# A change to a kernel

A Trainium2 kernel in raw Bass. Each change is traced through the code before it is run; then its result is given, and at the end why.

## The inputs

The reference program's inputs, by name, type and shape:

~~~text
x: float32 [8, 128, 256]
ctx_2048: float32 [8, 128, 256]
L0_xattn_ssm_kernel: float32 [16, 256]
L0_xattn_D: float32 [16]
L0_ffn_wq_gate: int32 [704, 256]
L0_ffn_s_gate: float32 [704]
L0_ffn_wq_up: int32 [704, 256]
L0_ffn_s_up: float32 [704]
L0_ffn_wq_down: int32 [256, 704]
L0_ffn_s_down: float32 [256]
~~~

## The kernel

This version passes the check below.

~~~python
from contextlib import ExitStack
import concourse.bass as bass
from concourse import mybir
F32 = mybir.dt.float32
F32R = mybir.dt.float32r
F16 = mybir.dt.float16
I32 = mybir.dt.int32
ALU = mybir.AluOpType
ACT = mybir.ActivationFunctionType
P = 128
B, H, C, L = 8, 16, 8, 256
HID = 704
ZERO_POINT = 128.0
EPS = 1e-5
HALVES = L // P
EXT = C + C // 2
PAIRS = C * (C // 2) + C // 2
COLS = B * PAIRS
TILE_HEADS = P // (B * C)
BLOCK_HEADS = 2 * TILE_HEADS
TILES = H // TILE_HEADS
BLOCKS = H // BLOCK_HEADS
ROWS = 2 * P
CHUNKS = -(-HID // P)
WARM_UP = 20
CHANNEL = B * TILE_HEADS
SPARE = 3 * CHANNEL
BACK = 4 * P + SPARE
CROSS = BACK + 3 * (P + SPARE)
TERMS = CROSS + P
SLOT_AT = [0, P, 2 * P, 3 * P, BACK, BACK + P + SPARE, BACK + 2 * (P + SPARE), CROSS]
def view(ap, offset, dims):
    return bass.AP(ap.tensor, ap.offset + offset, [list(ap.ap[0])] + [list(d) for d in dims])
def chunk_size(t):
    return min(P, HID - t * P)
def build(nc, x, ctx_ext, taps, skip, wg_t, s_gate, wu_t, s_up, wd_t, s_down, taps_pad, out):
    with ExitStack() as ctx:
        def sb(name, shape, dt=F32):
            return ctx.enter_context(nc.sbuf_tensor(name, shape, dt))
        def sem(name):
            return ctx.enter_context(nc.semaphore(name))
        x_sb = sb("x_sb", [P, TILES, L])
        k_ext = sb("k_ext", [P, H, HALVES, EXT * B])
        products = sb("products", [P, H, HALVES * COLS])
        windows = sb("windows", [P, BLOCK_HEADS, L])
        toeplitz = sb("toeplitz", [P, BLOCK_HEADS, L])
        taps_sb = sb("taps_sb", [H, P + L])
        skip_all = sb("skip_all", [P, H])
        anti = sb("anti", [P, P])
        skip_sb = sb("skip_sb", [H, 1])
        ident = sb("ident", [P, P])
        zeros = sb("zeros", [P, 2 * P], F16)
        q_rows = sb("q_rows", [P, 2, L])
        q_ext = sb("q_ext", [P, 2, TILE_HEADS * HALVES * EXT * B])
        terms = sb("terms", [P, 2, HALVES * TERMS])
        ident16 = sb("ident16", [P, P], F16)
        f_rows = sb("f_rows", [P, 2, L])
        f_row_parts = sb("f_row_parts", [P, 2, 2, L], F16)
        f_parts = sb("f_parts", [P, 2, HALVES, ROWS], F16)
        stats_q = sb("stats_q", [P, TILES, 6])
        moments_q = sb("moments_q", [P, TILES, 2])
        variance_q = sb("variance_q", [P, TILES])
        rstd_q = sb("rstd_q", [P, TILES])
        stats_f = sb("stats_f", [P, 2, 6])
        moments_f = sb("moments_f", [P, 2, 2])
        variance_f = sb("variance_f", [P, 2])
        rstd_f = sb("rstd_f", [P, 2])
        minus_half = sb("minus_half", [P, TILES])
        wg_int = sb("wg_int", [P, HALVES, HID], I32)
        wu_int = sb("wu_int", [P, HALVES, HID], I32)
        wd_int = sb("wd_int", [P, CHUNKS, L], I32)
        wg = sb("wg", [P, HALVES, HID], F16)
        wu = sb("wu", [P, HALVES, HID], F16)
        wd = sb("wd", [P, CHUNKS, L], F32R)
        sg_sb = sb("sg_sb", [P, CHUNKS])
        su_sb = sb("su_sb", [P, CHUNKS])
        sd_sb = sb("sd_sb", [P, L])
        gate_act = sb("gate_act", [P, CHUNKS, ROWS])
        hidden = sb("hidden", [P, CHUNKS, ROWS])
        h_hi = sb("h_hi", [P, CHUNKS, ROWS], F32R)
        h_lo = sb("h_lo", [P, CHUNKS, ROWS], F32R)
        ffn_out = sb("ffn_out", [P, 2, L])
        BANK = 512
        conv = [ctx.enter_context(nc.psum_tensor(f"conv{n}", [P, 2 * BANK], F32)) for n in range(2)]
        HALF0 = BANK - COLS
        turn = ctx.enter_context(nc.psum_tensor("turn", [P, BANK], F32))
        turn16 = turn[:, :].bitcast(F16).rearrange("p (n c l) -> p n c l", n=4, c=HALVES)[:, 0:2]
        gate_up = [ctx.enter_context(nc.psum_tensor(f"gate_up{n}", [P, 2, ROWS], F32)) for n in range(2)]
        down = ctx.enter_context(nc.psum_tensor("down", [P, 2, L], F32))
        taps_loaded = sem("taps_loaded")
        taps_ready = sem("taps_ready")
        taps_stored = sem("taps_stored")
        windows_loaded = [sem("window0_loaded"), sem("windows_loaded")]
        skip_loaded = sem("skip_loaded")
        windows_ready = sem("windows_ready")
        toeplitz_loaded = [sem(f"toeplitz_loaded{s}") for s in range(BLOCK_HEADS)]
        x0_loaded, x_loaded = sem("x0_loaded"), sem("x_loaded")
        k_loaded = [sem("k_head0_loaded"), sem("k_block0_loaded"), sem("k_block1_loaded"), sem("k_loaded")]
        w_loaded = [sem("wg_loaded"), sem("wu_loaded"), sem("wd_loaded")]
        w_ready = sem("w_ready")
        zeros_ready = sem("zeros_ready")
        ident_zeroed, ident_ready, anti_ready = sem("ident_zeroed"), sem("ident_ready"), sem("anti_ready")
        first_made = sem("first_made")
        made = sem("made")
        conv_done = sem("conv_done")
        half_ready = sem("half_ready")
        q_stats = sem("q_stats")
        q_moments = sem("q_moments")
        q_variance = sem("q_variance")
        q_rstd = sem("q_rstd")
        q_normed = sem("q_normed")
        q_turned = sem("q_turned")
        q_ready = sem("q_ready")
        terms_ready = sem("terms_ready")
        summed = sem("summed")
        x1_steps = sem("x1_steps")
        f_rstd = sem("f_rstd")
        f_steps = sem("f_steps")
        f_normed = sem("f_normed")
        f_turned = sem("f_turned")
        f_ready = sem("f_ready")
        gate_up_done = sem("gate_up_done")
        gate_act_ready = sem("gate_act_ready")
        hidden_ready = sem("hidden_ready")
        h_hi_ready = sem("h_hi_ready")
        h_lo_ready = sem("h_lo_ready")
        chunk_down = sem("chunk_down")
        waited = sem("waited")
        out_scaled = sem("out_scaled")
        out_ready = sem("out_ready")
        out_stored = sem("out_stored")
        credited = (chunk_down, hidden_ready, h_lo_ready, out_ready, out_scaled)
        def wait(eng, semaphore, per_block, block, offset):
            credit = 1 if semaphore in credited else 0
            if not isinstance(block, int) or per_block * block + offset > 0:
                eng.wait_ge(semaphore, block * per_block + (offset + credit))
        def wait_place(eng, semaphore, per_block, block, offset):
            wait(eng, semaphore, per_block, block, offset if isinstance(block, int) else max(offset, 0))
        def multiply_pairs(eng, n, done):
            k = k_ext[:, bass.ds(n, 1)]
            o = products[:, bass.ds(n, 1)]
            eng.tensor_tensor(
                view(o, 0, [[COLS, HALVES], [C * B, 4], [1, C * B]]),
                view(k, 0, [[EXT * B, HALVES], [0, 4], [1, C * B]]),
                view(k, 0, [[EXT * B, HALVES], [B, 4], [1, C * B]]), ALU.mult)
            eng.tensor_tensor(
                view(o, 4 * C * B, [[COLS, HALVES], [1, 4 * B]]),
                view(k, 0, [[EXT * B, HALVES], [1, 4 * B]]),
                view(k, 4 * B, [[EXT * B, HALVES], [1, 4 * B]]), ALU.mult).then_inc(done, 1)
        def subtract_high(eng, i, t):
            m = chunk_size(t)
            wait(eng, h_hi_ready, CHUNKS, i, t + 1)
            wait_place(eng, chunk_down, CHUNKS, i, t + 1 - CHUNKS)
            eng.tensor_tensor(h_lo[0:m, t, :], hidden[0:m, t, :], h_hi[0:m, t, :],
                              ALU.subtract).then_inc(h_lo_ready, 1)
        def add_ffn(eng, i, r):
            x1 = x_sb[:, bass.ds(i * 2 + r, 1), :]
            wait(eng, out_scaled, 2, i, r + 1)
            eng.tensor_tensor(x1, x1, ffn_out[:, r:r + 1, :], ALU.add).then_inc(out_ready, 1)
        def gate_up_of(i, t):
            if isinstance(i, int) and i == BLOCKS - 1 and t >= 2:
                n, half = divmod(t - 2, 2)
                return conv[n][:, half * BANK:(half + 1) * BANK].rearrange("p (n l) -> p n l", n=2)
            return gate_up[t % 2][:, :, :]
        block = ctx.enter_context(nc.Block())
        @block.sync
        def _(sp):
            def load_toeplitz(i, s):
                src = bass.AP(taps_pad.tensor, (i * BLOCK_HEADS + s) * (P + L) + 1, [[1, P], [1, L]])
                sp.dma_start(toeplitz[:, s, :], src).then_inc(toeplitz_loaded[s], 16)
            def store(i, r):
                wait(sp, out_ready, 2, i, r + 1)
                sp.dma_start(out_at(i, r), x_at(i, r)).then_inc(out_stored, 16)
            def out_at(i, r):
                return out[bass.ds((i * 2 + r) * P, P), :]
            def x_at(i, r):
                return x_sb[:, bass.ds(i * 2 + r, 1), :]
            sp.dma_start(k_ext[:, 0:1], ctx_ext[:, 0:1]).then_inc(k_loaded[0], 16)
            sp.dma_start(skip_all[:, :], skip.rearrange("h a -> (h a)").partition_broadcast(P)).then_inc(skip_loaded, 16)
            sp.dma_start(k_ext[:, 1:BLOCK_HEADS], ctx_ext[:, 1:BLOCK_HEADS]).then_inc(k_loaded[1], 16)
            sp.dma_start(windows[:, 1:, :],
                         bass.AP(taps.tensor, P + L + 1, [[1, P], [P + L, BLOCK_HEADS - 1], [1, L]]))\
                .then_inc(windows_loaded[1], 16)
            sp.dma_start(taps_sb[:, :], taps).then_inc(taps_loaded, 16)
            sp.dma_start(skip_sb[:, :], skip).then_inc(taps_loaded, 16)
            heads = slice(BLOCK_HEADS, 2 * BLOCK_HEADS)
            sp.dma_start(k_ext[:, heads], ctx_ext[:, heads]).then_inc(k_loaded[2], 16)
            sp.dma_start(x_sb[:, 2:TILES, :], x[ROWS:, :].rearrange("(t p) l -> p t l", p=P)).then_inc(x_loaded, 16)
            sp.wait_ge(taps_ready, 1)
            sp.dma_start(taps_pad, taps_sb[:, :]).then_inc(taps_stored, 16)
            sp.wait_ge(taps_stored, 16)
            for s in range(BLOCK_HEADS):
                load_toeplitz(1, s)
            sp.dma_start(wg_int[:, :, :], wg_t.rearrange("(c p) n -> p c n", p=P)).then_inc(w_loaded[0], 16)
            sp.dma_start(wu_int[:, :, :], wu_t.rearrange("(c p) n -> p c n", p=P)).then_inc(w_loaded[1], 16)
            heads = slice(2 * BLOCK_HEADS, H)
            sp.dma_start(k_ext[:, heads], ctx_ext[:, heads]).then_inc(k_loaded[3], 16)
            full = (CHUNKS - 1) * P
            sp.dma_start(wd_int[:, 0:CHUNKS - 1, :],
                         wd_t[0:full, :].rearrange("(t p) n -> p t n", p=P)).then_inc(w_loaded[2], 16)
            sp.dma_start(wd_int[0:HID - full, CHUNKS - 1, :], wd_t[full:HID, :]).then_inc(w_loaded[2], 16)
            sp.dma_start(sg_sb[:, :], s_gate).then_inc(w_loaded[2], 16)
            sp.dma_start(su_sb[:, :], s_up).then_inc(w_loaded[2], 16)
            sp.dma_start(sd_sb[:, :], s_down.partition_broadcast(P)).then_inc(w_loaded[2], 16)
            def reload(i):
                for s in range(BLOCK_HEADS):
                    wait(sp, conv_done, BLOCK_HEADS, i, s + 1)
                    load_toeplitz(i + 1, s)
            with sp.Fori(1, BLOCKS - 1) as i:
                reload(i)
                store(i - 1, 0)
                store(i - 1, 1)
            for i in range(BLOCKS - 2, BLOCKS):
                store(i, 0)
                store(i, 1)
            sp.wait_ge(out_stored, 16 * TILES)
        @block.gpsimd
        def _(pool):
            for semaphore in credited:
                pool.sem_inc(semaphore, 1)
            nc.gpsimd.memset(minus_half[:, :], -0.5).then_inc(half_ready, 1)
            nc.gpsimd.memset(ident[:, :], 0.0).then_inc(ident_zeroed, 1)
            nc.gpsimd.memset(anti[:, :], 0.0).then_inc(ident_zeroed, 1)
            pool.wait_ge(half_ready, 1)
            pool.wait_ge(ident_zeroed, 2)
            nc.gpsimd.affine_select(out=anti[:, :], in_=anti[:, :], compare_op=ALU.not_equal, fill=1.0,
                                    base=1 - P, pattern=[[1, P]], channel_multiplier=1).then_inc(anti_ready, 1)
            nc.gpsimd.affine_select(out=ident[:, :], in_=ident[:, :], compare_op=ALU.not_equal, fill=1.0,
                                    base=0, pattern=[[-1, P]], channel_multiplier=1).then_inc(ident_ready, 1)
            pool.wait_ge(ident_ready, 1)
            nc.gpsimd.tensor_copy(ident16[:, :], ident[:, :]).then_inc(ident_ready, 1)
            def root(base, power, result, done):
                nc.gpsimd.tensor_tensor(result, base, power, ALU.pow).then_inc(done, 1)
            def root_q(tiles, count):
                pool.wait_ge(q_variance, count)
                root(variance_q[:, tiles], minus_half[:, tiles], rstd_q[:, tiles], q_rstd)
            def root_f(i, r):
                wait(pool, x1_steps, 8, i, 4 * r + 4)
                wait(pool, f_normed, 2, i, r - 1)
                root(variance_f[:, r:r + 1], minus_half[:, 0:1], rstd_f[:, r:r + 1], f_rstd)
            def low_hidden(i, t):
                subtract_high(nc.gpsimd, i, t)
            def make(n):
                multiply_pairs(nc.gpsimd, n, made)
            def step(i):
                n = BLOCK_HEADS * i + BLOCK_HEADS
                low_hidden(i - 1, 0)
                make(n)
                low_hidden(i - 1, 1)
                make(n + 1)
                root_f(i, 0)
                low_hidden(i - 1, 2)
                low_hidden(i - 1, 3)
                root_f(i, 1)
                low_hidden(i - 1, 4)
                make(n + 2)
                low_hidden(i - 1, 5)
                make(n + 3)
                add_ffn(nc.gpsimd, i - 1, 0)
                add_ffn(nc.gpsimd, i - 1, 1)
            def last_step(i):
                low_hidden(i - 1, 0)
                root_f(i, 0)
                low_hidden(i - 1, 1)
                root_f(i, 1)
                for t in range(2, CHUNKS):
                    low_hidden(i - 1, t)
                add_ffn(nc.gpsimd, i - 1, 0)
                add_ffn(nc.gpsimd, i - 1, 1)
            root_q(slice(0, 2), 1)
            pool.wait_ge(k_loaded[1], 16)
            make(2)
            make(3)
            pool.wait_ge(k_loaded[2], 16)
            make(4)
            make(5)
            root_f(0, 0)
            root_q(slice(2, 4), 2)
            make(6)
            root_f(0, 1)
            root_q(slice(4, TILES), 3)
            make(7)
            pool.wait_ge(k_loaded[3], 16)
            with pool.Fori(1, BLOCKS - 1) as i:
                step(i)
            last_step(BLOCKS - 1)
        @block.scalar
        def _(act):
            def evict_q(i, r):
                wait(act, q_turned, 2, i, r + 1)
                wait(act, terms_ready, BLOCK_HEADS, i, 2 * r + 2 - BLOCK_HEADS)
                o, src = q_ext[:, r, :], turn[:, :]
                half, head = EXT * B, HALVES * EXT * B
                nc.scalar.activation(
                    view(o, 0, [[head, TILE_HEADS], [half, HALVES], [1, C * B]]),
                    view(src, 0, [[1, TILE_HEADS], [P, HALVES], [TILE_HEADS, C * B]]), ACT.Copy)
                nc.scalar.activation(
                    view(o, C * B, [[head, TILE_HEADS], [half, HALVES], [1, 4 * B]]),
                    view(src, 0, [[1, TILE_HEADS], [P, HALVES], [TILE_HEADS, 4 * B]]),
                    ACT.Copy).then_inc(q_ready, 1)
            def evict_f(i, r):
                wait(act, f_turned, 2, i, r + 1)
                nc.scalar.activation(f_parts[:, :, :, r * P:(r + 1) * P], turn16, ACT.Copy).then_inc(f_ready, 1)
            def gate(i, t):
                m = chunk_size(t)
                wait(act, gate_up_done, CHUNKS, i, t + 1)
                wait_place(act, hidden_ready, CHUNKS, i, t + 1 - CHUNKS)
                nc.scalar.activation(gate_act[0:m, t, :], gate_up_of(i, t)[0:m, 0, :], ACT.Silu,
                                     scale=sg_sb[0:m, t:t + 1]).then_inc(gate_act_ready, 1)
            def hidden_high(i, t):
                m = chunk_size(t)
                wait(act, hidden_ready, CHUNKS, i, t + 1)
                wait_place(act, chunk_down, CHUNKS, i, t + 1 - CHUNKS)
                nc.scalar.activation(h_hi[0:m, t, :], hidden[0:m, t, :], ACT.Copy).then_inc(h_hi_ready, 1)
            def convert(weights, integers):
                return nc.scalar.activation(weights, integers, ACT.Copy, bias=-ZERO_POINT)
            def convert_gate_up():
                act.wait_ge(w_loaded[0], 16)
                convert(wg[:, :, :], wg_int[:, :, :])
                act.wait_ge(w_loaded[1], 16)
                convert(wu[:, :, :], wu_int[:, :, :]).then_inc(w_ready, 1)
            def convert_down():
                act.wait_ge(w_loaded[2], 5 * 16)
                convert(wd[:, 0:CHUNKS - 1, :], wd_int[:, 0:CHUNKS - 1, :])
                m = chunk_size(CHUNKS - 1)
                convert(wd[0:m, CHUNKS - 1, :], wd_int[0:m, CHUNKS - 1, :]).then_inc(w_ready, 1)
            def step(i, current, following):
                if current:
                    evict_q(i, 1)
                for t in range(CHUNKS - 1):
                    gate(i - 1, t)
                    hidden_high(i - 1, t)
                gate(i - 1, CHUNKS - 1)
                if current:
                    evict_f(i, 0)
                hidden_high(i - 1, CHUNKS - 1)
                if current:
                    evict_f(i, 1)
                if following:
                    evict_q(i + 1, 0)
            def last_ffn(i):
                gate(i, 0)
                for t in range(1, CHUNKS):
                    gate(i, t)
                    hidden_high(i, t - 1)
                hidden_high(i, CHUNKS - 1)
            act.dma_start(windows[:, 0, :], bass.AP(taps.tensor, 1, [[1, P], [1, L]])).then_inc(windows_loaded[0], 16)
            act.dma_start(x_sb[:, 0:2, :], x[0:ROWS, :].rearrange("(t p) l -> p t l", p=P)).then_inc(x0_loaded, 16)
            nc.scalar.preload_act_table(ACT.Silu)
            evict_q(0, 0)
            evict_q(0, 1)
            convert_gate_up()
            evict_f(0, 0)
            evict_f(0, 1)
            evict_q(1, 0)
            convert_down()
            with act.Fori(1, BLOCKS - 1) as i:
                step(i, True, True)
            step(BLOCKS - 1, True, False)
            last_ffn(BLOCKS - 1)
        @block.vector
        def _(dve):
            dve.memset(zeros[:, :], 0.0).then_inc(zeros_ready, 1)
            def first_window(s):
                dve.scalar_tensor_tensor(out=windows[:, s, 0:P], in0=anti[:, :], scalar=skip_all[:, s:s + 1],
                                         in1=windows[:, s, 0:P], op0=ALU.mult, op1=ALU.add).then_inc(windows_ready, 1)
            def tile_of(i, r):
                return x_sb[:, bass.ds(i * 2 + r, 1), :].rearrange("p t l -> p (t l)")
            def variances_q(tiles, count):
                for t in tiles:
                    last = dve.bn_stats(stats_q[:, t, :], x_sb[:, t, :])
                last.then_inc(q_stats, 1)
                dve.wait_ge(q_stats, count)
                for t in tiles:
                    last = dve.bn_aggr(moments_q[:, t, :], stats_q[:, t, :])
                last.then_inc(q_moments, 1)
                dve.wait_ge(q_moments, count)
                dve.tensor_scalar(variance_q[:, tiles[0]:tiles[-1] + 1],
                                  view(moments_q[:, tiles[0], :], 1, [[2, len(tiles)]]), EPS, None,
                                  ALU.add).then_inc(q_variance, 1)
            def norm_q(i, r):
                tile = bass.ds(i * 2 + r, 1)
                wait(dve, q_turned, 2, i, r - 1)
                dve.tensor_scalar(q_rows[:, r, :], tile_of(i, r),
                                  moments_q[:, tile, 0:1].rearrange("p t c -> p (t c)"), rstd_q[:, tile],
                                  ALU.subtract, ALU.mult).then_inc(q_normed, 1)
            def wait_apart(semaphore, per_block, i, offset):
                wait(dve, semaphore, per_block, i, offset)
                dve.sem_inc(waited, 1)
            def add_attention(i, r):
                x1 = tile_of(i, r)
                wait(dve, summed, 2, i, r + 1)
                dve.tensor_tensor(x1, x1, turn[:, 0:L], ALU.add).then_inc(x1_steps, 1)
                wait_apart(x1_steps, 8, i, 4 * r + 1)
                dve.bn_stats(stats_f[:, r, :], x1).then_inc(x1_steps, 1)
                wait_apart(x1_steps, 8, i, 4 * r + 2)
                dve.bn_aggr(moments_f[:, r, :], stats_f[:, r, :]).then_inc(x1_steps, 1)
                wait(dve, x1_steps, 8, i, 4 * r + 3)
                dve.tensor_scalar(variance_f[:, r:r + 1], moments_f[:, r, 1:2], EPS, None,
                                  ALU.add).then_inc(x1_steps, 1)
            def norm_f(i, r):
                wait(dve, f_rstd, 2, i, r + 1)
                dve.tensor_scalar(f_rows[:, r, :], tile_of(i, r), moments_f[:, r, 0:1], rstd_f[:, r:r + 1],
                                  ALU.subtract, ALU.mult).then_inc(f_steps, 1)
                wait(dve, f_steps, 4, i, 2 * r + 1)
                wait(dve, f_turned, 2, i, r - 1)
                dve.tensor_copy(f_row_parts[:, r, 0, :], f_rows[:, r, :]).then_inc(f_steps, 1)
                wait(dve, f_steps, 4, i, 2 * r + 2)
                dve.tensor_tensor(f_row_parts[:, r, 1, :], f_rows[:, r, :], f_row_parts[:, r, 0, :],
                                  ALU.subtract).then_inc(f_normed, 1)
            def multiply_terms(i, s):
                r, h = s // TILE_HEADS, s % TILE_HEADS
                wait(dve, conv_done, BLOCK_HEADS, i, s + 1)
                if h == 0:
                    wait(dve, q_ready, 2, i, r + 1)
                    wait(dve, summed, 2, i, r - 1)
                y = conv[s % 2][:, :]
                q = q_ext[:, r, :]
                z = terms[:, r, :]
                half = EXT * B
                q0 = h * HALVES * half
                to = TILE_HEADS
                dve.tensor_tensor(view(z, h, [[TERMS, HALVES], [P, 4], [to, C * B]]),
                                  view(y, HALF0, [[COLS, HALVES], [C * B, 4], [1, C * B]]),
                                  view(q, q0, [[half, HALVES], [B, 4], [1, C * B]]), ALU.mult)
                dve.tensor_tensor(view(z, h + BACK + CHANNEL,
                                       [[TERMS, HALVES], [P + SPARE + CHANNEL, 3], [to, C * B]]),
                                  view(y, HALF0 + C * B, [[COLS, HALVES], [C * B, 3], [1, C * B]]),
                                  view(q, q0, [[half, HALVES], [0, 3], [1, C * B]]), ALU.mult)
                dve.tensor_tensor(view(z, h + BACK - 2 * CHANNEL,
                                       [[TERMS, HALVES], [P + SPARE + CHANNEL, 3], [to, 3 * B]]),
                                  view(y, HALF0 + (C + 5) * B, [[COLS, HALVES], [C * B, 3], [1, 3 * B]]),
                                  view(q, q0 + 5 * B, [[half, HALVES], [0, 3], [1, 3 * B]]), ALU.mult)
                dve.tensor_tensor(view(z, h + CROSS, [[TERMS, HALVES], [4 * CHANNEL, 2], [to, 4 * B]]),
                                  view(y, HALF0 + 4 * C * B, [[COLS, HALVES], [0, 2], [1, 4 * B]]),
                                  view(q, q0 + 4 * B, [[half, HALVES], [4 * B, 2], [1, 4 * B]]),
                                  ALU.mult).then_inc(terms_ready, 1)
            def hidden_units(i, t):
                m = chunk_size(t)
                wait(dve, gate_act_ready, CHUNKS, i, t + 1)
                wait_place(dve, h_lo_ready, CHUNKS, i, t + 1 - CHUNKS)
                dve.scalar_tensor_tensor(out=hidden[0:m, t, :], in0=gate_up_of(i, t)[0:m, 1, :],
                                         scalar=su_sb[0:m, t:t + 1], in1=gate_act[0:m, t, :],
                                         op0=ALU.mult, op1=ALU.mult).then_inc(hidden_ready, 1)
            def scale_out(i):
                wait(dve, chunk_down, CHUNKS, i, CHUNKS)
                for r in range(2):
                    wait_place(dve, out_ready, 2, i, r - 1)
                    dve.tensor_tensor(ffn_out[:, r, :], down[:, r, :], sd_sb[:, :],
                                      ALU.mult).then_inc(out_scaled, 1)
            def first_step():
                multiply_terms(0, 2)
                add_attention(0, 0)
                multiply_terms(0, 3)
                dve.wait_ge(x_loaded, 16)
                variances_q(range(2, 4), 2)
                dve.wait_ge(q_rstd, 2)
                norm_q(1, 0)
                norm_f(0, 0)
                add_attention(0, 1)
                norm_q(1, 1)
                norm_f(0, 1)
                variances_q(range(4, TILES), 3)
                multiply_terms(1, 0)
                multiply_terms(1, 1)
                dve.wait_ge(q_rstd, 3)
            def step(i):
                hidden_units(i - 1, 0)
                multiply_terms(i, 2)
                hidden_units(i - 1, 1)
                multiply_terms(i, 3)
                hidden_units(i - 1, 2)
                add_attention(i, 0)
                hidden_units(i - 1, 3)
                norm_q(i + 1, 0)
                norm_f(i, 0)
                add_attention(i, 1)
                hidden_units(i - 1, 4)
                norm_q(i + 1, 1)
                norm_f(i, 1)
                hidden_units(i - 1, 5)
                multiply_terms(i + 1, 0)
                scale_out(i - 1)
                multiply_terms(i + 1, 1)
            def last_step(i):
                multiply_terms(i, 2)
                hidden_units(i - 1, 0)
                multiply_terms(i, 3)
                add_attention(i, 0)
                hidden_units(i - 1, 1)
                norm_f(i, 0)
                add_attention(i, 1)
                hidden_units(i - 1, 2)
                norm_f(i, 1)
                for t in range(3, CHUNKS):
                    hidden_units(i - 1, t)
                scale_out(i - 1)
            def last_ffn(i):
                hidden_units(i, 0)
                for t in range(1, CHUNKS):
                    hidden_units(i, t)
                    subtract_high(dve, i, t - 1)
                subtract_high(dve, i, CHUNKS - 1)
                scale_out(i)
                for r in range(2):
                    add_ffn(dve, i, r)
            dve.wait_ge(k_loaded[0], 16)
            multiply_pairs(dve, 0, first_made)
            dve.wait_ge(windows_loaded[0], 16)
            dve.wait_ge(skip_loaded, 16)
            dve.wait_ge(anti_ready, 1)
            first_window(0)
            dve.wait_ge(x0_loaded, 16)
            variances_q(range(0, 2), 1)
            dve.wait_ge(k_loaded[1], 16)
            multiply_pairs(dve, 1, first_made)
            dve.wait_ge(windows_loaded[1], 16)
            first_window(1)
            dve.wait_ge(q_rstd, 1)
            norm_q(0, 0)
            norm_q(0, 1)
            first_window(2)
            first_window(3)
            dve.wait_ge(taps_loaded, 32)
            dve.tensor_tensor(taps_sb[:, P:P + 1], taps_sb[:, P:P + 1], skip_sb[:, :], ALU.add).then_inc(taps_ready, 1)
            multiply_terms(0, 0)
            multiply_terms(0, 1)
            first_step()
            with dve.Fori(1, BLOCKS - 1) as i:
                step(i)
            last_step(BLOCKS - 1)
            last_ffn(BLOCKS - 1)
        @block.tensor
        def _(pe):
            def turn_q(i, r):
                wait(pe, q_normed, 2, i, r + 1)
                if r == 0:
                    wait(pe, f_ready, 2, i, 0)
                else:
                    wait(pe, q_ready, 2, i, 1)
                for c in range(HALVES):
                    last = nc.tensor.transpose(turn[:, c * P:(c + 1) * P], q_rows[:, r, c * P:(c + 1) * P],
                                               ident[:, :])
                last.then_inc(q_turned, 1)
            def turn_f(i, r):
                wait(pe, f_normed, 2, i, r + 1)
                if r == 0:
                    wait(pe, x1_steps, 8, i, 5)
                else:
                    wait(pe, f_ready, 2, i, 1)
                for part in range(2):
                    for c in range(HALVES):
                        last = nc.tensor.transpose(turn16[:, part, c, :],
                                                   f_row_parts[:, r, part, c * P:(c + 1) * P], ident16[:, :])
                last.then_inc(f_turned, 1)
            def convolve(i, s):
                if isinstance(i, int) and i == 0:
                    if s < 2:
                        pe.wait_ge(first_made, s + 1)
                    else:
                        pe.wait_ge(made, s - 1)
                    pe.wait_ge(windows_ready, s + 1)
                else:
                    wait(pe, made, BLOCK_HEADS, i, s - 1)
                    wait(pe, toeplitz_loaded[s], 16, i, 0)
                wait(pe, terms_ready, BLOCK_HEADS, i, s - 1)
                y = conv[s % 2]
                halves = [products[:, bass.ds(i * BLOCK_HEADS + s, 1), c * COLS:(c + 1) * COLS]
                          .rearrange("p h n -> p (h n)") for c in range(HALVES)]
                matrix = windows if isinstance(i, int) and i == 0 else toeplitz
                within, across = matrix[:, s, 0:P], matrix[:, s, P:L]
                nc.tensor.matmul(y[:, HALF0:BANK], within, halves[0], start=True, stop=True)
                nc.tensor.matmul(y[:, BANK:BANK + COLS], within, halves[1], start=True, stop=False)
                nc.tensor.matmul(y[:, BANK:BANK + COLS], across, halves[0], start=False,
                                 stop=True).then_inc(conv_done, 1)
            def sum_terms(i, r):
                wait(pe, terms_ready, BLOCK_HEADS, i, 2 * r + 2)
                if r == 0:
                    wait(pe, q_ready, 2, i, 2)
                else:
                    wait(pe, x1_steps, 8, i, 1)
                z = terms[:, r, :]
                for c in range(HALVES):
                    for slot in range(C):
                        cols = view(z, c * TERMS + SLOT_AT[slot], [[1, P]])
                        last = nc.tensor.matmul(turn[:, c * P:(c + 1) * P], cols, ident[:, :],
                                                is_transpose=True, start=(slot == 0), stop=(slot == C - 1))
                last.then_inc(summed, 1)
            def gates(i, t):
                m = chunk_size(t)
                if t == 0:
                    wait(pe, f_ready, 2, i, 2)
                if not (isinstance(i, int) and i == BLOCKS - 1 and t >= 2):
                    wait_place(pe, hidden_ready, CHUNKS, i, t - 1)
                for n, w in enumerate((wg, wu)):
                    for c in range(HALVES):
                        for part in range(2):
                            last = nc.tensor.matmul(gate_up_of(i, t)[0:m, n, :], w[:, c, t * P:t * P + m],
                                                    f_parts[:, part, c, :], start=(c == 0 and part == 0),
                                                    stop=(c == HALVES - 1 and part == 1))
                last.then_inc(gate_up_done, 1)
            def downs(i, t):
                m = chunk_size(t)
                wait(pe, h_lo_ready, CHUNKS, i, t + 1)
                if t == 0:
                    pe.wait_ge(w_ready, 2)
                    wait_place(pe, out_scaled, 2, i, 0)
                for r in range(2):
                    for part in (h_hi, h_lo):
                        last = nc.tensor.matmul(down[:, r, :], part[0:m, t, r * P:(r + 1) * P], wd[0:m, t, :],
                                                start=(t == 0 and r == 0 and part is h_hi),
                                                stop=(t == CHUNKS - 1 and part is h_lo), skip_group_check=True)
                last.then_inc(chunk_down, 1)
            def warm_up():
                pe.wait_ge(zeros_ready, 1)
                for n in range(WARM_UP):
                    nc.tensor.matmul(turn[:, 0:2 * P], zeros[:, 0:P], zeros[:, :], start=True, stop=True)
            def first_step():
                convolve(0, 0)
                pe.wait_ge(ident_ready, 2)
                turn_q(0, 0)
                convolve(0, 1)
                turn_q(0, 1)
                convolve(0, 2)
                sum_terms(0, 0)
                convolve(0, 3)
                convolve(1, 0)
                sum_terms(0, 1)
                convolve(1, 1)
                turn_f(0, 0)
                turn_f(0, 1)
                turn_q(1, 0)
            def step(i):
                turn_q(i, 1)
                gates(i - 1, 0)
                convolve(i, 2)
                gates(i - 1, 1)
                convolve(i, 3)
                gates(i - 1, 2)
                downs(i - 1, 0)
                sum_terms(i, 0)
                gates(i - 1, 3)
                downs(i - 1, 1)
                sum_terms(i, 1)
                gates(i - 1, 4)
                downs(i - 1, 2)
                gates(i - 1, 5)
                turn_f(i, 0)
                convolve(i + 1, 0)
                turn_f(i, 1)
                downs(i - 1, 3)
                downs(i - 1, 4)
                turn_q(i + 1, 0)
                convolve(i + 1, 1)
                downs(i - 1, 5)
            def last_step(i):
                turn_q(i, 1)
                convolve(i, 2)
                gates(i - 1, 0)
                convolve(i, 3)
                sum_terms(i, 0)
                gates(i - 1, 1)
                sum_terms(i, 1)
                gates(i - 1, 2)
                downs(i - 1, 0)
                gates(i - 1, 3)
                downs(i - 1, 1)
                gates(i - 1, 4)
                downs(i - 1, 2)
                gates(i - 1, 5)
                turn_f(i, 0)
                downs(i - 1, 3)
                turn_f(i, 1)
                downs(i - 1, 4)
                downs(i - 1, 5)
            def last_ffn(i):
                for t in range(CHUNKS):
                    gates(i, t)
                for t in range(CHUNKS):
                    downs(i, t)
            warm_up()
            first_step()
            pe.wait_ge(w_ready, 1)
            with pe.Fori(1, BLOCKS - 1) as i:
                step(i)
            last_step(BLOCKS - 1)
            last_ffn(BLOCKS - 1)
def kernel(x, ctx_2048, L0_xattn_ssm_kernel, L0_xattn_D, L0_ffn_wq_gate, L0_ffn_s_gate, L0_ffn_wq_up,
           L0_ffn_s_up, L0_ffn_wq_down, L0_ffn_s_down):
    import numpy as np
    import concourse.bacc as bacc
    from concourse.bass_utils import run_bass_kernel_spmd
    rows = np.asarray(x).reshape(B, TILES, TILE_HEADS, C, L).transpose(1, 3, 0, 2, 4).reshape(TILES * P, L)
    k = np.asarray(ctx_2048).reshape(B, H, C, HALVES, P)[..., ::-1].transpose(4, 1, 3, 2, 0)
    k = np.concatenate([k, k[:, :, :, :4]], axis=3).reshape(P, H, HALVES, EXT * B)
    taps = np.zeros((H, P + L), np.asarray(L0_xattn_ssm_kernel).dtype)
    taps[:, P:] = np.asarray(L0_xattn_ssm_kernel)
    def columns(s):
        padded = np.zeros(CHUNKS * P, np.asarray(s).dtype)
        padded[:HID] = np.asarray(s)
        return padded.reshape(CHUNKS, P).T
    arrays = {
        "x": rows,
        "ctx_ext": k,
        "taps": taps,
        "skip": np.asarray(L0_xattn_D).reshape(H, 1),
        "wg_t": np.asarray(L0_ffn_wq_gate).T,
        "s_gate": columns(L0_ffn_s_gate),
        "wu_t": np.asarray(L0_ffn_wq_up).T,
        "s_up": columns(L0_ffn_s_up),
        "wd_t": np.asarray(L0_ffn_wq_down).T,
        "s_down": np.asarray(L0_ffn_s_down),
    }
    arrays = {name: np.ascontiguousarray(a) for name, a in arrays.items()}
    nc = bacc.Bacc("TRN2", target_bir_lowering=False, num_devices=1)
    args = [nc.dram_tensor(name, a.shape, mybir.dt.from_np(a.dtype), kind="ExternalInput").ap()
            for name, a in arrays.items()]
    taps_pad = nc.dram_tensor("taps_pad", (H, P + L), F32).ap()
    out = nc.dram_tensor("out", (H * B * C, L), F32, kind="ExternalOutput").ap()
    build(nc, *args, taps_pad, out)
    got = run_bass_kernel_spmd(nc, [arrays], core_ids=[0]).results[0]["out"]
    return np.asarray(got).reshape(TILES, C, B, TILE_HEADS, L).transpose(2, 0, 3, 1, 4).reshape(B, H * C, L)
~~~

## The check

Each version is built for the chip and then run in the instruction-level simulator with its race detector on. The run must end, and the outputs must be finite and agree with the reference within bounds. A version can fail by a data race, a semaphore race, a deadlock, NaN or inf, wrong values, a read of memory that it has not written, or a refusal by the build. The simulator fills memory that was never written with NaN and refuses most reads of bytes that still belong to an earlier tile.

## Change 1, to the kernel above

~~~diff
--- before.py
+++ after.py
@@ -22,7 +22,7 @@
 BLOCKS = H // BLOCK_HEADS
 ROWS = 2 * P
 CHUNKS = -(-HID // P)
-WARM_UP = 20
+WARM_UP = 16
 CHANNEL = B * TILE_HEADS
 SPARE = 3 * CHANNEL
 BACK = 4 * P + SPARE
@@ -57,6 +57,7 @@
         f_rows = sb("f_rows", [P, 2, L])
         f_row_parts = sb("f_row_parts", [P, 2, 2, L], F16)
         f_parts = sb("f_parts", [P, 2, HALVES, ROWS], F16)
+        last_f_parts = sb("last_f_parts", [P, 2, HALVES, ROWS], F16)
         stats_q = sb("stats_q", [P, TILES, 6])
         moments_q = sb("moments_q", [P, TILES, 2])
         variance_q = sb("variance_q", [P, TILES])
@@ -124,6 +125,7 @@
         hidden_ready = sem("hidden_ready")
         h_hi_ready = sem("h_hi_ready")
         h_lo_ready = sem("h_lo_ready")
+        last_h_lo_ready = sem("last_h_lo_ready")
         chunk_down = sem("chunk_down")
         waited = sem("waited")
         out_scaled = sem("out_scaled")
@@ -147,21 +149,25 @@
                 view(o, 4 * C * B, [[COLS, HALVES], [1, 4 * B]]),
                 view(k, 0, [[EXT * B, HALVES], [1, 4 * B]]),
                 view(k, 4 * B, [[EXT * B, HALVES], [1, 4 * B]]), ALU.mult).then_inc(done, 1)
+        def is_last(i):
+            return isinstance(i, int) and i == BLOCKS - 1
         def subtract_high(eng, i, t):
             m = chunk_size(t)
             wait(eng, h_hi_ready, CHUNKS, i, t + 1)
             wait_place(eng, chunk_down, CHUNKS, i, t + 1 - CHUNKS)
             eng.tensor_tensor(h_lo[0:m, t, :], hidden[0:m, t, :], h_hi[0:m, t, :],
-                              ALU.subtract).then_inc(h_lo_ready, 1)
+                              ALU.subtract).then_inc(last_h_lo_ready if is_last(i) else h_lo_ready, 1)
         def add_ffn(eng, i, r):
             x1 = x_sb[:, bass.ds(i * 2 + r, 1), :]
             wait(eng, out_scaled, 2, i, r + 1)
             eng.tensor_tensor(x1, x1, ffn_out[:, r:r + 1, :], ALU.add).then_inc(out_ready, 1)
         def gate_up_of(i, t):
-            if isinstance(i, int) and i == BLOCKS - 1 and t >= 2:
-                n, half = divmod(t - 2, 2)
+            if is_last(i) and t < 4:
+                n, half = divmod(t, 2)
                 return conv[n][:, half * BANK:(half + 1) * BANK].rearrange("p (n l) -> p n l", n=2)
             return gate_up[t % 2][:, :, :]
+        def f_parts_of(i):
+            return last_f_parts if is_last(i) else f_parts
         block = ctx.enter_context(nc.Block())
         @block.sync
         def _(sp):
@@ -274,8 +280,8 @@
             pool.wait_ge(k_loaded[2], 16)
             make(4)
             make(5)
+            root_q(slice(2, 4), 2)
             root_f(0, 0)
-            root_q(slice(2, 4), 2)
             make(6)
             root_f(0, 1)
             root_q(slice(4, TILES), 3)
@@ -300,7 +306,7 @@
                     ACT.Copy).then_inc(q_ready, 1)
             def evict_f(i, r):
                 wait(act, f_turned, 2, i, r + 1)
-                nc.scalar.activation(f_parts[:, :, :, r * P:(r + 1) * P], turn16, ACT.Copy).then_inc(f_ready, 1)
+                nc.scalar.activation(f_parts_of(i)[:, :, :, r * P:(r + 1) * P], turn16, ACT.Copy).then_inc(f_ready, 1)
             def gate(i, t):
                 m = chunk_size(t)
                 wait(act, gate_up_done, CHUNKS, i, t + 1)
@@ -324,39 +330,44 @@
                 convert(wd[:, 0:CHUNKS - 1, :], wd_int[:, 0:CHUNKS - 1, :])
                 m = chunk_size(CHUNKS - 1)
                 convert(wd[0:m, CHUNKS - 1, :], wd_int[0:m, CHUNKS - 1, :]).then_inc(w_ready, 1)
-            def step(i, current, following):
-                if current:
-                    evict_q(i, 1)
+            def step(i):
+                evict_q(i, 1)
                 for t in range(CHUNKS - 1):
                     gate(i - 1, t)
                     hidden_high(i - 1, t)
                 gate(i - 1, CHUNKS - 1)
-                if current:
-                    evict_f(i, 0)
+                evict_f(i, 0)
                 hidden_high(i - 1, CHUNKS - 1)
-                if current:
-                    evict_f(i, 1)
-                if following:
-                    evict_q(i + 1, 0)
+                evict_f(i, 1)
+                evict_q(i + 1, 0)
+            def last_step(i):
+                evict_q(i, 1)
+                for t in range(CHUNKS):
+                    gate(i - 1, t)
+                    if t == CHUNKS - 1:
+                        evict_f(i, 1)
+                    hidden_high(i - 1, t)
+                    if t == 3:
+                        evict_f(i, 0)
             def last_ffn(i):
                 gate(i, 0)
                 for t in range(1, CHUNKS):
                     gate(i, t)
                     hidden_high(i, t - 1)
                 hidden_high(i, CHUNKS - 1)
+            act.dma_start(x_sb[:, 0:2, :], x[0:ROWS, :].rearrange("(t p) l -> p t l", p=P)).then_inc(x0_loaded, 16)
             act.dma_start(windows[:, 0, :], bass.AP(taps.tensor, 1, [[1, P], [1, L]])).then_inc(windows_loaded[0], 16)
-            act.dma_start(x_sb[:, 0:2, :], x[0:ROWS, :].rearrange("(t p) l -> p t l", p=P)).then_inc(x0_loaded, 16)
             nc.scalar.preload_act_table(ACT.Silu)
             evict_q(0, 0)
             evict_q(0, 1)
             convert_gate_up()
+            evict_q(1, 0)
             evict_f(0, 0)
             evict_f(0, 1)
-            evict_q(1, 0)
             convert_down()
             with act.Fori(1, BLOCKS - 1) as i:
-                step(i, True, True)
-            step(BLOCKS - 1, True, False)
+                step(i)
+            last_step(BLOCKS - 1)
             last_ffn(BLOCKS - 1)
         @block.vector
         def _(dve):
@@ -387,27 +398,49 @@
             def wait_apart(semaphore, per_block, i, offset):
                 wait(dve, semaphore, per_block, i, offset)
                 dve.sem_inc(waited, 1)
-            def add_attention(i, r):
+            def add_sum(i, r):
                 x1 = tile_of(i, r)
                 wait(dve, summed, 2, i, r + 1)
                 dve.tensor_tensor(x1, x1, turn[:, 0:L], ALU.add).then_inc(x1_steps, 1)
+            def row_stats(i, r):
                 wait_apart(x1_steps, 8, i, 4 * r + 1)
-                dve.bn_stats(stats_f[:, r, :], x1).then_inc(x1_steps, 1)
+                dve.bn_stats(stats_f[:, r, :], tile_of(i, r)).then_inc(x1_steps, 1)
+            def row_moments(i, r):
                 wait_apart(x1_steps, 8, i, 4 * r + 2)
                 dve.bn_aggr(moments_f[:, r, :], stats_f[:, r, :]).then_inc(x1_steps, 1)
+            def row_variance(i, r):
                 wait(dve, x1_steps, 8, i, 4 * r + 3)
                 dve.tensor_scalar(variance_f[:, r:r + 1], moments_f[:, r, 1:2], EPS, None,
                                   ALU.add).then_inc(x1_steps, 1)
-            def norm_f(i, r):
+            def norm_rows(i, r):
                 wait(dve, f_rstd, 2, i, r + 1)
                 dve.tensor_scalar(f_rows[:, r, :], tile_of(i, r), moments_f[:, r, 0:1], rstd_f[:, r:r + 1],
                                   ALU.subtract, ALU.mult).then_inc(f_steps, 1)
+            def high_rows(i, r):
                 wait(dve, f_steps, 4, i, 2 * r + 1)
                 wait(dve, f_turned, 2, i, r - 1)
                 dve.tensor_copy(f_row_parts[:, r, 0, :], f_rows[:, r, :]).then_inc(f_steps, 1)
+            def low_rows(i, r):
                 wait(dve, f_steps, 4, i, 2 * r + 2)
                 dve.tensor_tensor(f_row_parts[:, r, 1, :], f_rows[:, r, :], f_row_parts[:, r, 0, :],
                                   ALU.subtract).then_inc(f_normed, 1)
+            def add_attention(i, r):
+                add_sum(i, r)
+                row_stats(i, r)
+                row_moments(i, r)
+                row_variance(i, r)
+            def norm_f(i, r):
+                norm_rows(i, r)
+                high_rows(i, r)
+                low_rows(i, r)
+            def norm_f_and_add_attention(i):
+                norm_rows(i, 0)
+                add_sum(i, 1)
+                high_rows(i, 0)
+                row_stats(i, 1)
+                low_rows(i, 0)
+                row_moments(i, 1)
+                row_variance(i, 1)
             def multiply_terms(i, s):
                 r, h = s // TILE_HEADS, s % TILE_HEADS
                 wait(dve, conv_done, BLOCK_HEADS, i, s + 1)
@@ -449,19 +482,18 @@
                     dve.tensor_tensor(ffn_out[:, r, :], down[:, r, :], sd_sb[:, :],
                                       ALU.mult).then_inc(out_scaled, 1)
             def first_step():
+                dve.wait_ge(x_loaded, 16)
+                variances_q(range(2, 4), 2)
                 multiply_terms(0, 2)
                 add_attention(0, 0)
                 multiply_terms(0, 3)
-                dve.wait_ge(x_loaded, 16)
-                variances_q(range(2, 4), 2)
                 dve.wait_ge(q_rstd, 2)
                 norm_q(1, 0)
-                norm_f(0, 0)
-                add_attention(0, 1)
                 norm_q(1, 1)
+                norm_f_and_add_attention(0)
                 norm_f(0, 1)
+                multiply_terms(1, 0)
                 variances_q(range(4, TILES), 3)
-                multiply_terms(1, 0)
                 multiply_terms(1, 1)
                 dve.wait_ge(q_rstd, 3)
             def step(i):
@@ -473,8 +505,7 @@
                 add_attention(i, 0)
                 hidden_units(i - 1, 3)
                 norm_q(i + 1, 0)
-                norm_f(i, 0)
-                add_attention(i, 1)
+                norm_f_and_add_attention(i)
                 hidden_units(i - 1, 4)
                 norm_q(i + 1, 1)
                 norm_f(i, 1)
@@ -483,35 +514,35 @@
                 scale_out(i - 1)
                 multiply_terms(i + 1, 1)
             def last_step(i):
+                hidden_units(i - 1, 0)
                 multiply_terms(i, 2)
-                hidden_units(i - 1, 0)
                 multiply_terms(i, 3)
                 add_attention(i, 0)
                 hidden_units(i - 1, 1)
-                norm_f(i, 0)
-                add_attention(i, 1)
+                norm_f_and_add_attention(i)
                 hidden_units(i - 1, 2)
                 norm_f(i, 1)
                 for t in range(3, CHUNKS):
                     hidden_units(i - 1, t)
-                scale_out(i - 1)
             def last_ffn(i):
                 hidden_units(i, 0)
                 for t in range(1, CHUNKS):
                     hidden_units(i, t)
                     subtract_high(dve, i, t - 1)
+                    if t == 1:
+                        scale_out(i - 1)
                 subtract_high(dve, i, CHUNKS - 1)
                 scale_out(i)
                 for r in range(2):
                     add_ffn(dve, i, r)
             dve.wait_ge(k_loaded[0], 16)
             multiply_pairs(dve, 0, first_made)
+            dve.wait_ge(x0_loaded, 16)
+            variances_q(range(0, 2), 1)
             dve.wait_ge(windows_loaded[0], 16)
             dve.wait_ge(skip_loaded, 16)
             dve.wait_ge(anti_ready, 1)
             first_window(0)
-            dve.wait_ge(x0_loaded, 16)
-            variances_q(range(0, 2), 1)
             dve.wait_ge(k_loaded[1], 16)
             multiply_pairs(dve, 1, first_made)
             dve.wait_ge(windows_loaded[1], 16)
@@ -534,9 +565,11 @@
         def _(pe):
             def turn_q(i, r):
                 wait(pe, q_normed, 2, i, r + 1)
-                if r == 0:
+                if isinstance(i, int) and i == 1 and r == 0:
+                    pe.wait_ge(x1_steps, 5)
+                else:
                     wait(pe, f_ready, 2, i, 0)
-                else:
+                if r == 1:
                     wait(pe, q_ready, 2, i, 1)
                 for c in range(HALVES):
                     last = nc.tensor.transpose(turn[:, c * P:(c + 1) * P], q_rows[:, r, c * P:(c + 1) * P],
@@ -544,7 +577,9 @@
                 last.then_inc(q_turned, 1)
             def turn_f(i, r):
                 wait(pe, f_normed, 2, i, r + 1)
-                if r == 0:
+                if isinstance(i, int) and i == 0 and r == 0:
+                    pe.wait_ge(q_ready, 3)
+                elif r == 0:
                     wait(pe, x1_steps, 8, i, 5)
                 else:
                     wait(pe, f_ready, 2, i, 1)
@@ -590,18 +625,23 @@
                 m = chunk_size(t)
                 if t == 0:
                     wait(pe, f_ready, 2, i, 2)
-                if not (isinstance(i, int) and i == BLOCKS - 1 and t >= 2):
+                if not is_last(i):
                     wait_place(pe, hidden_ready, CHUNKS, i, t - 1)
+                elif t >= 4:
+                    wait(pe, hidden_ready, CHUNKS, i, t + 1 - CHUNKS)
                 for n, w in enumerate((wg, wu)):
                     for c in range(HALVES):
                         for part in range(2):
                             last = nc.tensor.matmul(gate_up_of(i, t)[0:m, n, :], w[:, c, t * P:t * P + m],
-                                                    f_parts[:, part, c, :], start=(c == 0 and part == 0),
+                                                    f_parts_of(i)[:, part, c, :], start=(c == 0 and part == 0),
                                                     stop=(c == HALVES - 1 and part == 1))
                 last.then_inc(gate_up_done, 1)
             def downs(i, t):
                 m = chunk_size(t)
-                wait(pe, h_lo_ready, CHUNKS, i, t + 1)
+                if is_last(i):
+                    pe.wait_ge(last_h_lo_ready, t + 1)
+                else:
+                    wait(pe, h_lo_ready, CHUNKS, i, t + 1)
                 if t == 0:
                     pe.wait_ge(w_ready, 2)
                     wait_place(pe, out_scaled, 2, i, 0)
@@ -627,9 +667,9 @@
                 convolve(1, 0)
                 sum_terms(0, 1)
                 convolve(1, 1)
+                turn_q(1, 0)
                 turn_f(0, 0)
                 turn_f(0, 1)
-                turn_q(1, 0)
             def step(i):
                 turn_q(i, 1)
                 gates(i - 1, 0)
@@ -655,8 +695,8 @@
                 downs(i - 1, 5)
             def last_step(i):
                 turn_q(i, 1)
+                gates(i - 1, 0)
                 convolve(i, 2)
-                gates(i - 1, 0)
                 convolve(i, 3)
                 sum_terms(i, 0)
                 gates(i - 1, 1)
@@ -665,16 +705,18 @@
                 downs(i - 1, 0)
                 gates(i - 1, 3)
                 downs(i - 1, 1)
+                turn_f(i, 0)
                 gates(i - 1, 4)
                 downs(i - 1, 2)
                 gates(i - 1, 5)
-                turn_f(i, 0)
+                turn_f(i, 1)
                 downs(i - 1, 3)
-                turn_f(i, 1)
+                gates(i, 0)
                 downs(i - 1, 4)
+                gates(i, 1)
                 downs(i - 1, 5)
             def last_ffn(i):
-                for t in range(CHUNKS):
+                for t in range(2, CHUNKS):
                     gates(i, t)
                 for t in range(CHUNKS):
                     downs(i, t)
~~~

### Trace

**1. Hunks in order.**
- `WARM_UP` goes from 20 to 16. New SBUF `last_f_parts`, new semaphore `last_h_lo_ready`.
- `subtract_high` increments the new semaphore for block 3. `gate_up_of` maps block 3, t<4 to the four `conv` banks and t=4,5 to `gate_up`. `f_parts_of` is added.
- Pool: `root_q(2:4)` moves before `root_f(0,0)`.
- Scalar: `evict_f` target; `last_step` moves `evict_f(3,0)` and `evict_f(3,1)`; the two first DMAs swap; `evict_q(1,0)` goes before `evict_f(0,*)`.
- Vector: attention and norm are split and interleaved; first and last steps are reordered; `scale_out(2)` moves into `last_ffn`.
- PE: waits in `turn_q`, `turn_f`, `gates` and `downs`; orders of the first and last steps; `gates(3,0..1)` moves into `last_step`.

**2. Constants.** BLOCKS=4, BLOCK_HEADS=4, CHUNKS=6, COLS=288. `last_f_parts` is 2·2·256·2 = 2048 bytes per partition. The largest others are `products` 36864, four 6144-byte hidden buffers and `terms` 19456; the sum is about 155 KiB against roughly 208. PSUM is 4+1+2+1 = 8 banks, unchanged.

**3. Who holds `turn` in the first step?** PE now runs `sum_terms(0,1)`, `turn_q(1,0)`, `turn_f(0,0)`, `turn_f(0,1)`, then `turn_q(1,1)`. `turn_q(1,0)` overwrites sums that `add_sum(0,1)` reads; its `pe.wait_ge(x1_steps, 5)` is exactly that add (r=0 gives 4 increments). `turn_f(0,0)` overwrites what `evict_q(1,0)` reads, and `q_ready` 3 is that eviction. `turn_f(0,1)` waits `f_ready` 1. `turn_q(1,1)` waits `f_ready` 2 as well as `q_ready` 3, so both evictions of f are over. In the loop `i` is a register, so the general branch applies: `turn_q(2,0)` waits `f_ready` 4.

**4. Does the first step cycle?** DVE `norm_q(1,1)` needs `q_turned` 2, given by `turn_q(0,1)`. `norm_rows(0,0)` needs `f_rstd` 1: Pool passes `root_q(2:4)` on `q_variance` 2, now raised before `multiply_terms(0,2)`, then `root_f(0,0)` on `x1_steps` 4. `add_sum(0,1)` needs `summed` 2; PE reaches it after `convolve(1,0)`, which wants `made` 3, from make(4), ahead of both roots. `multiply_terms(1,0)` needs `q_ready` 3: Scalar has `convert_gate_up` before it, whose loads wait on `taps_ready`, raised before `multiply_terms(0,0)`. `evict_q(1,0)` also waits `terms_ready` 2, which frees `q_ext[:,0]`. `root_f(0,1)` wants `x1_steps` 8, and `row_variance(0,1)` depends on nothing later. No cycle.

**5. Interleaved norm.** Is the count of `x1_steps` still in order? r=0 ends at 8i+4; `add_sum(i,1)` makes 8i+5, `row_stats` waits it, `row_moments` waits 8i+6, `row_variance` 8i+7. `f_steps` goes 4i+1 (norm), 4i+2 (high), and `low_rows` waits 4i+2. The interleaved operations touch slot 1 of `stats_f` and `moments_f`, while `norm_rows(i,0)` reads slot 0. Same-engine reads of fresh data each have their semaphore wait, as the Trainium skill's VectorE text requires. In a middle trip, i=2, `sum_terms(2,1)` comes after `downs(1,1)`, whose `low_hidden(1,1)` precedes `root_f(2,0)` on Pool. That dependence runs forward.

**6. Last step, PE against the others.** `turn_q(3,1)` needs `q_normed` 8, `f_ready` 6, `q_ready` 7, all from trip 2. `gates(2,0)` feeds gate(2,0), then `hidden_units(2,0)`, now first on DVE. `convolve(3,2)` and `(3,3)` need `made` 13 and 14 and `terms_ready` 13 and 14, from Pool and DVE trip 2. `gates(2,1)` and `sum_terms(3,1)` follow; DVE does the add, hidden(2,1), then `norm_f_and_add_attention(3)`. `downs(2,1)` wants low(2,1), after `root_f(3,0)` on Pool, which needs `x1_steps` 28 and, from trip 2, `f_normed` 5. `turn_f(3,0)` wants `f_normed` 7, `x1_steps` 29: reachable. `gates(2,4)` wants hidden(2,2), next on DVE.

**7. Scalar's moved `evict_f(3,*)`.** `evict_f(3,0)` stands after high(2,3), needing hidden(2,3) from `gates(2,3)`, already issued. PE's `turn_f(3,1)` waits `f_ready` 7 only after `gates(2,5)`, so gate(2,4) and gate(2,5) are not held by it. `evict_f(3,1)` waits `f_turned` 8, which needs norm(3,1) on DVE, before hidden(2,3). Could it overwrite operands of `gates(2,4)`? The writes land in `last_f_parts`. Its only readers, `gates(3,*)`, follow `f_ready` 8, so both halves are written first.

**8. `conv` banks for block 3.** `gates(3,0)` writes `conv[0]` bank 0 while `multiply_terms(3,2)` once read it. `f_ready` 8 follows both norms and, through `sum_terms(3,1)`, `terms_ready` 16, so all four banks are free. Each block-3 t below 4 has its own bank and starts with `start=True`. At t=4 the wait is 18+4+1-6 = 17 plus credit: hidden(2,4), last reader of `gate_up[0]`. At t=5 it is 18: hidden(2,5), last reader of `gate_up[1]`. Scalar's read precedes hidden through `gate_act_ready`, so bank collisions are shut out too.

**9. Split semaphore.** `h_lo_ready` now gets 18 increments, all from Pool. `hidden_units(3,t)` waits 13+t, at most 18: low(2,t), the last reader of `hidden[t]`. `downs(3,t)` waits `last_h_lo_ready` t+1, raised only by DVE in order. The name is not in `credited` and uses a bare `wait_ge`, so no offset is lost.

**10. Delayed `scale_out(2)`.** It waits `chunk_down` 18. Before it DVE needs hidden(3,1) and high(3,0). `gates(3,1)` is issued before `downs(2,5)`, and neither depends on `scale_out(2)`. High(3,0) waits `chunk_down` 13, `downs(2,0)`. `downs(3,0)` waits `out_scaled` 6, so `down` is not overwritten early; PE stands there with all gates issued, which lets DVE go on. `ffn_out` reuse: `out_ready` 3 and 4, given by Pool in trip 2. `scale_out(3)` waits 5 and 6, after Pool's `add_ffn(2,*)`, so DVE's final increments cannot be taken for Pool's.

**11. Startup.** The swapped DMAs have separate semaphores; each reader keeps its wait (`x0_loaded`, `windows_loaded[0]`). Sixteen warm-up matmuls still precede the first transpose on PE and no value of theirs is used.

**12. Weighing.** No place fails. The riskiest new access is block 3's early gate matmuls into `conv` and from `last_f_parts`; `wait(pe, f_ready, 2, i, 2)` orders both. Next is `turn` with its swapped transposes, ordered by `x1_steps` 5 and `q_ready` 3. Arithmetic is unchanged. The forecast is a pass.

Verdict before the run: it passes the check (chance of passing: 93 in 100).

### Result

The version passed the check.

## Why change 1 passed

A near version failed with a semaphore race:

~~~text
SemaphoreRace: DVE (I-1043) increments semaphore 148:h_lo_ready from 19 to 20 and is not ordered after PE (I-1649)'s wait for it >= 19, which can be met by Pool (I-444) (incremented it to 19) and also by this update: on hardware the wait may pass after either.
~~~

From that version to this one:

~~~diff
--- before.py
+++ after.py
@@ -126,4 +126,5 @@
         h_hi_ready = sem("h_hi_ready")
         h_lo_ready = sem("h_lo_ready")
+        last_h_lo_ready = sem("last_h_lo_ready")
         chunk_down = sem("chunk_down")
         waited = sem("waited")
@@ -149,4 +150,6 @@
                 view(k, 0, [[EXT * B, HALVES], [1, 4 * B]]),
                 view(k, 4 * B, [[EXT * B, HALVES], [1, 4 * B]]), ALU.mult).then_inc(done, 1)
+        def is_last(i):
+            return isinstance(i, int) and i == BLOCKS - 1
         def subtract_high(eng, i, t):
             m = chunk_size(t)
@@ -154,11 +157,9 @@
             wait_place(eng, chunk_down, CHUNKS, i, t + 1 - CHUNKS)
             eng.tensor_tensor(h_lo[0:m, t, :], hidden[0:m, t, :], h_hi[0:m, t, :],
-                              ALU.subtract).then_inc(h_lo_ready, 1)
+                              ALU.subtract).then_inc(last_h_lo_ready if is_last(i) else h_lo_ready, 1)
         def add_ffn(eng, i, r):
             x1 = x_sb[:, bass.ds(i * 2 + r, 1), :]
             wait(eng, out_scaled, 2, i, r + 1)
             eng.tensor_tensor(x1, x1, ffn_out[:, r:r + 1, :], ALU.add).then_inc(out_ready, 1)
-        def is_last(i):
-            return isinstance(i, int) and i == BLOCKS - 1
         def gate_up_of(i, t):
             if is_last(i) and t < 4:
@@ -638,5 +639,8 @@
             def downs(i, t):
                 m = chunk_size(t)
-                wait(pe, h_lo_ready, CHUNKS, i, t + 1)
+                if is_last(i):
+                    pe.wait_ge(last_h_lo_ready, t + 1)
+                else:
+                    wait(pe, h_lo_ready, CHUNKS, i, t + 1)
                 if t == 0:
                     pe.wait_ge(w_ready, 2)
~~~

The riskiest place is the low-part subtraction of block 3. DVE runs `subtract_high(dve, i, 0)` before the moved `scale_out(i - 1)`, while Pool may still owe block 2's last one.

In the near version both incremented `h_lo_ready`. `downs(2,5)` on PE waits 6·2+6 plus the credit = 19, which Pool's last subtraction supplies. DVE's first subtraction of block 3 waits only `h_hi_ready` 19 and `chunk_down` 14 (credit included), and the h_lo wait before it, in `hidden_units(3,1)`, is 15. None of these needs Pool's last increment or PE's wait, so DVE's increment could also meet the 19. The message names this: DVE "from 19 to 20", PE's wait ">= 19", Pool "incremented it to 19". On that order PE could read `h_lo` chunk 5 too early (not run).

Here `then_inc(last_h_lo_ready if is_last(i) else h_lo_ready, 1)` and `pe.wait_ge(last_h_lo_ready, t + 1)` leave Pool alone on the old semaphore and DVE alone on the new one.

The kernel before the change shared the semaphore safely: `scale_out(i - 1)` ended `last_step`, and its `chunk_down` wait of 19 put every DVE increment after `downs(2,5)`. The rule, that an increment able to meet a wait must be ordered after it or after the increments that the wait counted, fits the message.

On a chip. No chip run of this version is shown, and a pass in the simulator leaves that open.

The trace in hindsight. The forecast was right. Step 9 decided it: it gives each semaphore one incrementing engine for the subtractions, and step 10 covers the moved `scale_out(2)`. Neither says that the move took away the order which had made sharing safe.

Three slips, none touching the result. Step 2 says "The largest others are" `products`, the hidden buffers and `terms`; `k_ext`, at 16·2·96·4 = 12288 bytes, is larger than any 6144-byte buffer. Its total of about 155 KiB recounts correctly. Step 9 says `h_lo_ready` "now gets 18 increments"; the credit makes 19, all from Pool. Steps 9 and 10 also give their waits without the credit: `hidden_units(3,t)` waits 14+t, `scale_out(2)` waits `chunk_down` 19 and `out_ready` 4 and 5, high(3,0) waits `chunk_down` 14, `downs(3,0)` waits `out_scaled` 7, and `scale_out(3)` waits `out_ready` 6 and 7; the operations named stay the same.

The pass settles, for the simulator, the `turn` hand-over in step 3, the cycles asked about in steps 4 and 6, and the `conv` banks in step 8.

To carry over. When a wait on a consumer is moved later past increments by a second engine on a shared semaphore, check whether those increments can still come before the first engine's last one and meet the consumer's wait; separate semaphores close it.
